# A change to a kernel

A Trainium2 kernel in raw Bass. Each change is traced through the code before it is run; then its result is given, and at the end why.

## The inputs

From the reference program:

~~~python
kernel_name = 'mk_vit_tower_d1_tok_img4096_r4_139fcb'
~~~

The reference program's inputs, by name, type and shape:

~~~text
x: float32 [16, 128, 64, 2]
L0_tok_log_dt: float32 [128]
L0_tok_B: float32 [128, 64, 2]
L0_tok_inv_A_real: float32 [128, 64]
L0_tok_A_imag: float32 [128, 64]
L0_attn_wq: float32 [1024, 1024]
L0_attn_wk: float32 [1024, 1024]
L0_attn_wv: float32 [1024, 1024]
L0_attn_wo: float32 [1024, 1024]
L0_ffn_qweight_t: int8 [1024, 1024]
L0_ffn_wscale: float32 [1024]
L0_ffn_bias: float32 [1024]
~~~

## The kernel

This version passes the check below. Parts that the changes do not touch are left out, as marked.

~~~python
from contextlib import ExitStack
import concourse.bass as bass
from concourse import mybir
F32 = mybir.dt.float32
F16 = mybir.dt.float16
BF16 = mybir.dt.bfloat16
I32 = mybir.dt.int32
I8 = mybir.dt.int8
ALU = mybir.AluOpType
ACT = mybir.ActivationFunctionType
AX_X = mybir.AxisListType.X
P = 128
# ... lines 13 to 41 left out
def vit_block(nc, x, log_dt, B, inv_A_real, A_imag, wq, wk, wv, wo, w8, wscale, bias, consts, out):
    NB, H, L = out.shape
# ... lines 44 to 47 left out
    HC = 8
    NCH = H // HC
    NS = P // NA
    assert (NB * NA, H, HEADS * HD, tuple(x.shape)) == (P, P, L, (2, P, H, NB))
    V, K, Q, O = range(4)
# ... lines 53 to 56 left out
    with ExitStack() as ctx:
        def sb(name, shape, dt=F32, c=ctx):
            return c.enter_context(nc.sbuf_tensor(name, shape, dt))
        def sem(name):
            return ctx.enter_context(nc.semaphore(name))
        def sems(name):
            return [sem(f"{name}0"), sem(f"{name}1")]
# ... lines 64 to 70 left out
        def both(halves, r):
            return halves.rearrange("p (f r n) -> p f r n", f=2, r=2)[:, :, r]
        def split(rows_):
            return rows_.rearrange("p (f n) -> p f n", f=2)
# ... lines 75 to 85 left out
        consts_in = sem("consts_in")
        wt = sb("wt", [P, 4, NA, 2, 2, HALF], F16)
        wf = sb("wf", [P, NA, L], BF16)
        kl = sb("kl", [P, L])
        xs = sb("xs", [P, 2, L], F16)
        xt = sb("xt", [P, 2, 2, 4, P], F16)
        vh = sb("vh", [P, HEADS, HD + 1], F16)
        vl = sb("vl", [P, HEADS, HD], F16)
        pj = ctx.enter_context(nc.psum_tensor("pj", [P, 2, HALF], F32))
        AHEAD = 2
        blocks = wt[:].rearrange("p m k f r n -> p (m k) (f r n)").bitcast(F32)
        mats = [wv, wk, wq, wo]
        w_in = [sem(f"w_in{j}") for j in range(4 * NA)]
        abs_rdy, abs_summed = sem("abs_rdy"), sem("abs_summed")
        scale_rdy, chain_w = sem("scale_rdy"), sem("chain_w")
        tile_scaled, tile_high, tile_low = sem("tile_scaled"), sem("tile_high"), sem("tile_low")
        k_stored = sems("k_stored")
        pch, sum1, sum2 = sem("pch"), sem("sum1"), sem("sum2")
        stats_rdy, root_rdy = sems("stats"), sems("root")
        rows_loaded, x_rdy, x_high, x_low = sem("rows_loaded"), sem("x_rdy"), sem("x_high"), sem("x_low")
        rows_turned, x_stored = sems("rows_turned"), sem("x_stored")
        v_half, last_turned = sem("v_half"), sem("last_turned")
        ones_set, v_full, v_high, v_low, v_stored = sem("ones_set"), sem("v_full"), sem("v_high"), sem("v_low"), sem("v_stored")
        def part_of(space, start, *dims):
            size = 1
            for d in dims:
                size *= d
            t = space[:, start:start + size]
            names = "abcd"[:len(dims)]
            if len(dims) > 1:
                t = t.rearrange(f"p ({' '.join(names)}) -> p {' '.join(names)}", **{c: d for c, d in zip(names[1:], dims[1:])})
            return t, start + size
        def staged(j):
            return blocks[:, j + AHEAD]
        SUM_ORDER = (V, O, K, Q)
        def scales_before(m):
            return SUM_ORDER.index(m)
        def power(dve, chain, allmx, ms):
            chain(dve.tensor_scalar(allmx, allmx, 1e-30, None, ALU.max))
            chain(dve.tensor_scalar(allmx.bitcast(I32), allmx.bitcast(I32), 0x7F800000, None, ALU.bitwise_and))
            chain(dve.reciprocal(wscl[:, ms], allmx))
            chain(dve.tensor_scalar(unscale[:, ms], allmx, 1.0 / W_TOP, None, ALU.mult))
            dve.tensor_scalar(wscl[:, ms], wscl[:, ms], W_TOP, None, ALU.mult).then_inc(scale_rdy, 1)
        def scaled_tile(j):
            return wscl[:, j // NA:j // NA + 1], wt[:, j // NA, j % NA]
        NEXT_LAST, LAST_ROWS = NCH - 2, NCH - 1
        def values_bank(n, hf):
            return ops[:, hf].rearrange("p k t -> p (k t)") if n == LAST_ROWS else pj[:, hf]
        def load_rows(sp, n, rows_):
            for parity in k_stored:
                sp.wait_ge(parity, 16 * (n + 1))
            if n == 0:
                sp.wait_ge(abs_rdy, 2 * NA)
            if n != LAST_ROWS:
# ... lines 140 to 146 stand in the diff
            if n == LAST_ROWS:
# ... lines 148 to 154 stand in the diff
                    else:
                        sp.wait_ge(v_full, 2 * n)
                sp.dma_start_transpose(turned[:, f].rearrange("p r k t -> p (r k) t"), hs_(halves, f, L)).then_inc(rows_turned[f], 16)
        def store_rows(sp, n, halves):
            sp.wait_ge(x_low, n + 1)
            sp.dma_start(x_dram.rearrange("h c n -> (h c) n")[P * n:P * n + P], halves).then_inc(x_stored, 16)
        def store_values(sp, n):
            sp.wait_ge(v_high, 2 * (n + 1))
            sp.wait_ge(v_low, 2 * (n + 1))
            sp.dma_start(vh_dram.rearrange("h c n -> (h c) n")[P * n:P * n + P], vh[:].rearrange("p j d -> p (j d)")).then_inc(v_stored, 16)
            sp.dma_start(vl_dram.rearrange("h c n -> (h c) n")[P * n:P * n + P], vl[:].rearrange("p j d -> p (j d)")).then_inc(v_stored, 16)
        def half_statistics(dve, n, which, src, hf):
            last = dve.bn_stats(st[:, which, 6 * hf:6 * hf + 6], hs_(src, hf))
            if hf:
                last.then_inc((sum1, sum2)[which], 1)
                dve.wait_ge((sum1, sum2)[which], n + 1)
                dve.bn_aggr(st[:, which, 12:14], st[:, which, 0:12]).then_inc(stats_rdy[which], 1)
        def normed(dve, n, which, dst, src):
            dve.wait_ge(root_rdy[which], n + 1)
            return dve.tensor_scalar(dst, src, st[:, which, 12:13], st[:, which, 19:20], ALU.subtract, ALU.mult)
        def rows_statistics(dve, n, rows_):
            dve.wait_ge(rows_loaded, 16 * (n + 1))
            for hf in range(2):
                half_statistics(dve, n, 0, rows_, hf)
        def rows_normed(dve, n, rows_):
            normed(dve, n, 0, rows_, rows_).then_inc(x_rdy, 1)
        roots = [0]
        def inverse_root(pool, n, which):
            pool.wait_ge(stats_rdy[which], n + 1)
            variance, root, half, poly = (st[:, which, c:c + 1] for c in (13, 16, 17, 18))
            shrink, top = ((minus_xhalf, x3halves), (minus_half, three_halves))[which]
            todo = ((variance, variance, eps, ALU.add), (root, variance, minus_half, ALU.pow),
                    (half, variance, shrink, ALU.mult), (poly, root, root, ALU.mult),
                    (poly, poly, half, ALU.mult), (poly, poly, top, ALU.add))
            for step in todo:
                pool.tensor_tensor(*step).then_inc(pch, 1)
                roots[0] += 1
                pool.wait_ge(pch, roots[0])
            pool.tensor_tensor(st[:, which, 19:20], root, poly, ALU.mult).then_inc(root_rdy[which], 1)
        def rows_high(act, n, rows_, halves):
            act.wait_ge(x_rdy, n + 1)
            if n == 0:
                act.wait_ge(abs_rdy, 2 * NA)
            elif n != LAST_ROWS:
                act.wait_ge(x_stored, 16 * n)
                for half in rows_turned:
                    act.wait_ge(half, 16 * n)
            act.activation(both(halves, 0), split(rows_), ACT.Copy).then_inc(x_high, 1)
        def rows_low(pool, n, rows_, halves):
            pool.wait_ge(x_high, n + 1)
            pool.tensor_tensor(both(halves, 1), split(rows_), both(halves, 0), ALU.subtract).then_inc(x_low, 1)
        def values_high(act, n, hf):
            act.wait_ge(v_full, 2 * n + hf + 1)
            need(act, v_stored, 32 * n)
            act.activation(vh[:, 16 * hf:16 * hf + 16, 0:HD], values_bank(n, hf).rearrange("p (j d) -> p j d", d=HD), ACT.Copy,
                           scale=V_SHIFT / X_SCALE).then_inc(v_high, 1)
        def values_low(dve, n, hf):
            dve.wait_ge(v_high, 2 * n + hf + 1)
            hh = slice(16 * hf, 16 * hf + 16)
            dve.scalar_tensor_tensor(out=vl[:, hh], in0=values_bank(n, hf).rearrange("p (j d) -> p j d", d=HD), scalar=V_SHIFT / X_SCALE,
                                     in1=vh[:, hh, 0:HD], op0=ALU.mult, op1=ALU.subtract).then_inc(v_low, 1)
# ... lines 216 to 222 left out
        def values(pe, n, turned, hf, ks=range(NA)):
# ... lines 224 to 233 left out
            return product(pe, V, hf, values_bank(n, hf), lambda k: turned[:, k // 4, 0, k % 4], lambda k: turned[:, k // 4, 1, k % 4], v_full, ks)
        def values_in_parts(pe, n, turned):
            for part in range(2):
                for hf in range(2):
                    last = values(pe, n, turned, hf, range(4 * part, 4 * part + 4))
                if part == 0:
                    last.then_inc(v_half, 1)
        xs_rows = xs[:].rearrange("p r n -> p (r n)")
        with ExitStack() as s12:
            def tb(name, shape, dt=F32):
                return s12.enter_context(nc.sbuf_tensor(name, shape, dt))
            PARTS = 4
            HP, CP = H // PARTS, NCH // PARTS
            GP = HC // 4
            U, W, PT, RT = range(4)
            xq = tb("xq", [P, 2, 2, 2 * HC, NB])
# ... lines 250 to 256 left out
            fa = tb("fa", [P, 2, HC, NB, NA])
            wide = wf[:].rearrange("p k n -> p (k n)").bitcast(F32)
            rest = blocks[:, O * NA + AHEAD:(O + 1) * NA].rearrange("p j n -> p (j n)")
            mags, at = part_of(wide, 0, 2, HC, NA, NS)
            mags2, at = part_of(wide, at, 2, HC, NA, NS)
            fb, at = part_of(rest, 0, 2, HC, NB, NA)
# ... lines 263 to 272 left out
            out_stages = [kl[:], xs[:].rearrange("p r n -> p (r n)").bitcast(F32), xt[:].rearrange("p f r k t -> p (f r k t)").bitcast(F32),
# ... lines 274 to 278 left out
            k_full, k_taken = sem("k_full"), sem("k_taken")
            out_in = w_in[O * NA:]
            params_in, ones_rdy = sem("params_in"), sem("ones_rdy")
            x_in = sems("x_in")
            chain_s = sem("chain_s")
            turn_rdy, small_rdy, small_sin, plain_rdy = sem("turn_rdy"), sem("small_rdy"), sem("small_sin"), sem("plain_rdy")
            expo_rdy, frac_rdy = sem("expo_rdy"), sem("frac_rdy")
            z0_rdy, zp_rdy, zr_rdy, z8_rdy = sem("z0_rdy"), sem("zp_rdy"), sem("zr_rdy"), sem("z8_rdy")
            half_sin = sem("half_sin")
            sin0, sinp_rdy, sinr_rdy, sin8 = sem("sin0"), sem("sinp_rdy"), sem("sinr_rdy"), sem("sin8")
            tables_rdy, tab_rdy = sem("tables_rdy"), sem("tab_rdy")
            pq_rdy, rs_rdy, f1_rdy, sum_rdy = sem("pq_rdy"), sem("rs_rdy"), sem("f1_rdy"), sem("sum_rdy")
            def col(n):
                return wk1[:, n]
            dt, er, dec, theta, frac, f16, f128 = (col(n) for n in range(6, 13))
            ai, first_b, second_b = par[:, 2], par[:, 3], par[:, 4]
            def hs(q):
                return slice(q * HC, (q + 1) * HC)
            def hp(p):
                return slice(p * HP, (p + 1) * HP)
            def tab(kind, p=None):
                return tabs[:, kind] if p is None else tabs[:, kind, hp(p)]
            def over_entries(t, p, n):
                return t[:, hp(p)].unsqueeze(2).to_broadcast([P, HP, n])
            def counts(n):
# ... lines 304 to 315 stand in the diff
                return pj[:, 0] if m == O else ps_m[:]
            block = s12.enter_context(nc.Block(no_gpsimd_drain=True))
            @block.sync
            def _(sp):
                sp.dma_start(par[:, 0], log_dt).then_inc(params_in, 16)
                sp.dma_start(par[:, 1], inv_A_real).then_inc(params_in, 16)
                sp.dma_start(par[:, 2], A_imag).then_inc(params_in, 16)
                sp.dma_start(par[:, 3:5], B.rearrange("t p h -> p t h")).then_inc(params_in, 16)
                sp.dma_start(cst[:], consts).then_inc(consts_in, 16)
                def matrix(m):
                    for j in range(m * NA, (m + 1) * NA):
                        sp.dma_start(staged(j), mats[m][(j % NA) * P:(j % NA + 1) * P, :]).then_inc(w_in[j], 16)
                def out_tile(n):
                    if n >= STAGES:
                        sp.wait_ge(abs_rdy, NA + n - STAGES + 1)
                    sp.dma_start(out_stages[n % STAGES], wo[n * P:(n + 1) * P, :]).then_inc(out_in[n], 16)
                def x_pair(e):
                    if e >= 2:
                        sp.wait_ge(f1_rdy, 4 * (e - 1))
                    for part in range(2):
                        sp.dma_start(xq[:, e % 2, part], x[part][:, 2 * HC * e:2 * HC * (e + 1)]).then_inc(x_in[e % 2], 16)
                matrix(V)
                x_pair(0)
                for n in range(STAGES):
                    out_tile(n)
                matrix(K)
                x_pair(1)
                for n in range(STAGES, NA):
                    out_tile(n)
                matrix(Q)
# ... lines 346 to 361 stand in the diff
            def _(pool):
                n = [0]
                def chain(ins):
                    n[0] += 1
                    ins.then_inc(chain_s, 1)
                    pool.wait_ge(chain_s, n[0])
                def fraction(out_, scale_):
                    chain(pool.tensor_scalar(out_, frac, scale_, None, ALU.mult))
                    chain(pool.tensor_scalar(par[:, 0], out_, ROUND, None, ALU.add))
                    chain(pool.tensor_scalar(par[:, 0], par[:, 0], ROUND, None, ALU.subtract))
                    pool.tensor_tensor(out_, out_, par[:, 0], ALU.subtract).then_inc(frac_rdy, 1)
                pool.memset(ones[:], 1.0).then_inc(ones_rdy, 1)
                pool.memset(vh[:, :, HD:HD + 1], 1.0).then_inc(ones_set, 1)
                pool.wait_ge(consts_in, 16)
                pool.wait_ge(params_in, 64)
                chain(pool.tensor_scalar(first_b, first_b, column(C_SIGN2), None, ALU.mult))
                chain(pool.tensor_scalar(second_b, second_b, 2.0, None, ALU.mult))
                pool.wait_ge(turn_rdy, 2)
                fraction(f16, 16.0)
                pool.wait_ge(frac_rdy, 1)
                fraction(f128, 128.0)
                pool.wait_ge(frac_rdy, 2)
                chain(pool.tensor_tensor(par[:, 0], er, er, ALU.mult))
                chain(pool.tensor_tensor(par[:, 1], ai, ai, ALU.mult))
                pool.tensor_tensor(col(15), par[:, 0], par[:, 1], ALU.add).then_inc(plain_rdy, 1)
                def lows(js):
                    for j in js:
                        _, dst = scaled_tile(j)
                        pool.wait_ge(tile_high, j + 1)
# ... lines 391 to 400 stand in the diff
                n = [0]
                def chain(ins):
                    n[0] += 1
                    ins.then_inc(chain_w, 1)
                    dve.wait_ge(chain_w, n[0])
                def stt(out_, in0, scalar, in1, op0, op1):
                    return dve.scalar_tensor_tensor(out=out_, in0=in0, scalar=scalar, in1=in1, op0=op0, op1=op1)
                def tt(out_, in0, in1, op):
                    return dve.tensor_tensor(out_, in0, in1, op)
                def first_angles(p):
                    chain(tt(ya, over_entries(frac, p, NS), counts(NS), ALU.mult))
                    chain(dve.tensor_scalar(ta, ya, ROUND, None, ALU.add))
                    stt(ya, ta, ROUND, ya, ALU.subtract, ALU.subtract).then_inc(z0_rdy, 1)
                def second_angles(p):
                    chain(tt(y1, over_entries(f16, p, NA), counts(NA), ALU.mult))
# ... lines 416 to 491 left out
                def scale(m):
                    dve.wait_ge(abs_summed, (scales_before(m) + 1) * NA)
                    chain(dve.tensor_reduce(allmx[:, m:m + 1], sum_bank(m), AX_X, ALU.max))
                    power(dve, chain, allmx[:, m:m + 1], slice(m, m + 1))
# ... lines 496 to 500 left out
                chain(dve.tensor_scalar(col(0), theta, 1.0 / TWO_PI, ROUND, ALU.mult, ALU.add))
                chain(dve.tensor_scalar(col(0), col(0), ROUND, None, ALU.subtract))
                for part in (PI2_HI, PI2_MID, PI2_LO):
                    chain(stt(theta, col(0), -part, theta, ALU.mult, ALU.add))
                dve.tensor_scalar(frac, theta, 1.0 / TWO_PI, None, ALU.mult).then_inc(turn_rdy, 1)
                dve.wait_ge(turn_rdy, 2)
                dve.wait_ge(consts_in, 16)
                first_angles(0)
                chain(dve.tensor_scalar(col(4), frac, ROUND, None, ALU.add))
                stt(col(3), col(4), ROUND, frac, ALU.subtract, ALU.subtract).then_inc(small_rdy, 1)
                decay_step()
                dve.wait_ge(frac_rdy, 1)
                second_angles(0)
                dve.wait_ge(frac_rdy, 2)
                block_angles(0)
                coefficients()
# ... lines 517 to 526 stand in the diff
                    if q >= 2:
                        dve.wait_ge(k_full, (q - 1) * GP)
                    tq = ps_t[:, q % 2, 0:4 * HC * NA].rearrange("p (t h e) -> p t h e", t=4, e=NA)
# ... lines 530 to 537 stand in the diff
                            dve.wait_ge(rs_rdy, q + 1)
# ... lines 539 to 554 stand in the diff
                            first_angles(p + 1)
                            second_angles(p + 1)
                            block_angles(p + 1)
                        if q % CP == 1:
# ... lines 559 to 568 stand in the diff
                    for n in ns:
                        j = SUMMED_TILES[n]
                        if j // NA == O:
                            act.wait_ge(out_in[j % NA], 16)
                        else:
                            act.wait_ge(w_in[j], 16)
                        if n >= 2:
                            act.wait_ge(abs_summed, n - 1)
                        tile = out_stages[j % NA % STAGES] if j // NA == O else staged(j)
                        act.activation(ring[:, n % 2], tile, ACT.Abs).then_inc(abs_rdy, 1)
                def copied(q):
                    act.wait_ge(tables_rdy, q // CP + 1)
                    if q >= 2:
                        act.wait_ge(f1_rdy, 2 * (q - 1))
                    act.activation(ps_t[:, q % 2, 0:4 * HC * NA].rearrange("p (t n) -> p t n", t=4),
                                   tabs[:, :, hs(q)].rearrange("p t h e -> p t (h e)"), ACT.Copy).then_inc(tab_rdy, 1)
# ... lines 585 to 615 left out
                    act.activation(y8, y8, ACT.Sin, scale=-SIN_SCALE).then_inc(sin8, 1)
                absolutes(range(4))
                act.wait_ge(turn_rdy, 1)
                for e, entries, step in ((stab, NS, 1.0), (tab(PT), NA, 16.0), (tab(U), NA, 128.0)):
                    for k in range(entries):
                        last = act.activation(e[:, :, k], dec, ACT.Exp, scale=step * k)
                    last.then_inc(expo_rdy, 1)
                act.wait_ge(small_rdy, 1)
                act.activation(col(4), col(3), ACT.Sin, scale=-SIN_SCALE).then_inc(small_sin, 1)
                act.activation(col(5), col(3), ACT.Sin, scale=-0.5 * SIN_SCALE).then_inc(small_sin, 1)
                act.wait_ge(consts_in, 16)
                sines(0)
                absolutes(range(4, NA + STAGES))
                copied(0)
                copied(1)
                absolutes(range(NA + STAGES, EARLY_ABS))
# ... lines 632 to 663 stand in the diff
                    for n in ns:
                        j = SUMMED_TILES[n]
                        if n >= 2 * NA and n % NA == 0:
                            pe.wait_ge(scale_rdy, n // NA)
                        pe.wait_ge(abs_rdy, n + 1)
                        for hf in range(2):
                            last = pe.matmul(sum_bank(j // NA), ones[:], ring[:, n % 2, hf * HALF:(hf + 1) * HALF],
                                             start=(j % NA, hf) == (0, 0), stop=(j % NA, hf) == (NA - 1, 1))
                        last.then_inc(abs_summed, 1)
# ... lines 673 to 680 stand in the diff
                        g = (q * HC + h) // 4
                        if h % 4 == 0 and g >= 3:
                            pe.wait_ge(k_taken, g - 2)
                        o = ps_k[:, g % 3, h % 4]
                        for f in (fa, fb):
                            last = pe.matmul(o, f[:, q % 2, h].rearrange("p c a -> p (c a)"), mags[:, q % 2, h].rearrange("p s t -> p (s t)"),
                                             start=f is fa, stop=f is fb)
                        if h % 4 == 3:
# ... lines 689 to 694 stand in the diff
        qr = sb("qr", [P, 2, HALF])
        qs = sb("qs", [P, 2, 2, HALF], F16)
        qt, kt = sb("qt", [P, 2, 2, 4, P], F16), sb("kt", [P, 2, 2, 4, P], F16)
        pr = sb("pr", [P, 2, 4, P])
        o = sb("o", [P, HEADS, HD])
        osp = sb("osp", [P, 2, 2, HALF], F16)
        ot = sb("ot", [P, 2, 2, 4, P], F16)
        q8t = sb("q8t", [P, NA, P], BF16)
        wsc, bia = sb("wsc", [P, L]), sb("bia", [P, L])
        negmax = sb("negmax", [P, WAVES, 4])
        rden = sb("rden", [P, 2, 4])
        coef = sb("coef", [P, 5])
        quant = sb("quant", [P, 3])
        last_scale_of_ffn = sb("last_scale_of_ffn", [P, 1])[:]
        pt = wt[:, V, 1:4].rearrange("p b f r n -> p b (f r n)")[:, :, 0:2 * 4 * P].rearrange("p b (r j t) -> p b r j t", r=2, t=P)
        psp = wt[:, V, 4:7].rearrange("p b f r n -> p b (f r n)")[:, :, 0:2 * 4 * P].rearrange("p b (r n) -> p b r n", r=2)
        last_ot = wt[:, V, 7].rearrange("p f r n -> p (f r n)").rearrange("p (f r k t) -> p f r k t", f=2, r=2, t=P)
        last_rows_out = wt[:, Q, 0].rearrange("p f r n -> p (f r n)").bitcast(F32)
# ... lines 713 to 715 left out
        rows_in, coef_rdy = sem("rows_in"), sem("coef_rdy")
        h_in, stored = sems("h_in"), sems("stored")
        dch = sem("dch")
        masked, den_rdy = sem("masked"), sem("den_rdy")
        x_turned = sems("x_turned")
        q_full, q_sin, q_rot = sem("q_full"), sem("q_sin"), sem("q_rot")
        q_high, q_low, q_turned = sem("q_high"), sem("q_low"), sem("q_turned")
        k_full3, k_sin, k_rot = sem("k_full3"), sem("k_sin"), sem("k_rot")
        k_high, k_low, k_turned = sem("k_high"), sem("k_low"), sem("k_turned")
        v_in = sems("v_in")
        s_full, max_found, max_taken, p_rdy = sem("s_full"), sem("max_found"), sem("max_taken"), sem("p_rdy")
        ph_rdy, pl_rdy = sem("ph_rdy"), sem("pl_rdy")
        p_turned = [sem(f"p_turned{b}") for b in range(3)]
        pv_full, o_normed = sem("pv_full"), sem("o_normed")
        o_high, o_low, o_turned = sem("o_high"), sem("o_low"), sems("o_turned")
        op_full, op_taken = sem("op_full"), sem("op_taken")
        x2_rdy, hbias_rdy, q8_rdy, q8_turned = sem("x2_rdy"), sem("hbias_rdy"), sem("q8_rdy"), sem("q8_turned")
        f_full, f_taken, out_rdy = sem("f_full"), sem("f_taken"), sem("out_rdy")
        last_q8, last_q8_turned = sems("last_q8"), sems("last_q8_turned")
        last_out, ffn_scale_rdy = sems("last_out"), sem("ffn_scale_rdy")
# ... lines 736 to 750 left out
        xts = [xs_rows.rearrange("p (f r k t) -> p f r k t", f=2, r=2, t=P), xt[:]]
        last_rows, last_halves = o[:].rearrange("p h d -> p (h d)"), qs[:].rearrange("p a r n -> p (a r n)")
        w8_words = [t[:].bitcast(I32).rearrange("p (k c) -> p k c", c=L // 4) for t in (hb, tmp)]
        w8_in, w8_rdy = sem("w8_in"), sem("w8_rdy")
        out_high, out_low = sem("out_high"), sem("out_low")
        W_OUT = range(O * NA, (O + 1) * NA)
# ... lines 757 to 760 left out
        def _(sp):
            def load_residual(b):
                if b == 0:
                    sp.wait_ge(w8_rdy, 4)
                elif b == 1:
                    sp.wait_ge(x_low, NEXT_LAST + 1)
# ... lines 767 to 774 left out
            def normed_turned(b):
                if b == 0:
                    sp.wait_ge(x_stored, 16 * NCH)
                    for half in rows_turned:
                        sp.wait_ge(half, 16 * (NEXT_LAST + 1))
                elif b == 1:
                    sp.wait_ge(v_full, 2 * NCH)
# ... lines 782 to 784 left out
            def load_values(b, hf):
                if b == 0:
                    sp.wait_ge(v_stored, 32 * NCH)
# ... lines 788 to 810 left out
                if b < LAST:
                    need(sp, op_full, 2 * b)
                sp.dma_start_transpose(turned_outputs(b)[:, hf].rearrange("p r k t -> p (r k) t"),
                                       osp[:, hf].rearrange("p r n -> p (r n)")).then_inc(o_turned[hf], 16)
            def quantised_turned(b):
                sp.wait_ge(q8_rdy, b + 1)
                need(sp, f_full, 2 * b)
                sp.dma_start_transpose(q8t[:], q8).then_inc(q8_turned, 16)
            def last_quantised_turned(hf):
                sp.wait_ge(last_q8[hf], 1)
                sp.wait_ge(f_full, 2 * LAST)
                sp.dma_start_transpose(q8t[:, 4 * hf:4 * hf + 4], hs_(q8, hf)).then_inc(last_q8_turned[hf], 16)
            def last_stored(hf):
                sp.wait_ge(last_out[hf], 1)
                sp.dma_start(hs_(out[LAST], hf), hs_(stream(LAST), hf)).then_inc(stored[LAST % 2], 16)
# ... lines 826 to 832 stand in the diff
            turn_rows(sp, LAST_ROWS, xt[:], last_halves)
            store_rows(sp, LAST_ROWS, last_halves)
            normed_turned(0)
            store_values(sp, NEXT_LAST)
            for n, words in enumerate(w8_words):
                sp.dma_start(words, w8.rearrange("(k p) n -> p k n", p=P)[:, 4 * n:4 * n + 4]).then_inc(w8_in, 16)
            load_out(W_OUT[0:2])
            queries_turned(0, 0)
            keys_turned(0, 0)
            store_values(sp, LAST_ROWS)
            normed_turned(1)
            for hf in range(2):
                load_values(0, hf)
            for w in range(2):
                probabilities_turned(0, w)
# ... lines 848 to 921 left out
        def _(pool):
# ... lines 923 to 943 left out
            inverse_root(pool, NEXT_LAST, 0)
            rows_low(pool, NEXT_LAST, kl[:], xs_rows)
            inverse_root(pool, LAST_ROWS, 0)
            rows_low(pool, LAST_ROWS, last_rows, last_halves)
# ... lines 948 to 966 left out
            for i in range(1, LAST):
                for w in range(WAVES):
# ... lines 969 to 974 left out
                    if w == 7 and i < LAST - 1:
                        inverse_root(pool, i - 1, 1)
# ... lines 977 to 985 left out
            inverse_root(pool, LAST - 2, 1)
# ... lines 987 to 998 left out
            inverse_root(pool, LAST - 1, 1)
            outputs_low(LAST, 1)
            add_bias(LAST - 1)
            inverse_root(pool, LAST, 1)
            add_bias(LAST)
        @block.vector
        def _(dve):
# ... lines 1006 to 1072 left out
                    dve.wait_ge(rows_in, 32)
                dve.wait_ge(f_full, n)
                dve.scalar_tensor_tensor(out=product_, in0=ffn_bank(b, hf), scalar=factor, in1=hs_(wsc, hf),
                                         op0=ALU.mult, op1=ALU.mult).then_inc(f_taken, 1)
                dve.wait_ge(f_taken, n)
                if place == 0:
                    dve.wait_ge(hbias_rdy, b + 1)
                last = dve.tensor_tensor(hs_(stream(b), hf), hs_(stream(b), hf), product_, ALU.add)
                if b == LAST:
                    last.then_inc(last_out[hf], 1)
                elif place == 1:
                    last.then_inc(out_rdy, 1)
            def out_lows(js):
                for j in js:
                    dve.wait_ge(out_high, j % NA + 1)
                    dve.scalar_tensor_tensor(out=wt[:, O, j % NA, :, 1], in0=out_staged(j).rearrange("p (f n) -> p f n", f=2),
# ... lines 1089 to 1094 stand in the diff
                                      ALU.mult, ALU.mult).then_inc(coef_rdy, 1)
            dve.tensor_scalar(coef[:, 4:5], unscale[:, V:V + 1], unscale[:, O:O + 1], 1.0 / V_SHIFT,
                              ALU.mult, ALU.mult).then_inc(coef_rdy, 1)
            dve.wait_ge(coef_rdy, 5)
            rows_normed(dve, NEXT_LAST, kl[:])
            rows_statistics(dve, LAST_ROWS, last_rows)
            values_low(dve, NCH - 3, 0)
            rows_normed(dve, LAST_ROWS, last_rows)
            values_low(dve, NCH - 3, 1)
            for hf in range(2):
                values_low(dve, NEXT_LAST, hf)
            values_low(dve, LAST_ROWS, 0)
            queries_rotated(0, 0)
            keys_rotated(0, 0)
            values_low(dve, LAST_ROWS, 1)
            for w in range(3):
# ... lines 1111 to 1201 left out
        def _(act):
# ... lines 1203 to 1225 left out
                need(act, pl_rdy, g - 1)
                for j in range(4):
                    last = act.activation(pr[:, g % 2, j], sc[:, w % 4, j], ACT.Exp, bias=negmax[:, w, j:j + 1])
                last.then_inc(p_rdy, 1)
                act.wait_ge(p_rdy, g + 1)
                need(act, p_turned[g % 3], 16 * (g // 3))
                act.activation(psp[:, g % 3, 0], pr[:, g % 2].rearrange("p j t -> p (j t)"), ACT.Copy).then_inc(ph_rdy, 1)
            def outputs_high(b, hf):
                act.wait_ge(o_normed, WAVES * b + 4 * hf + 4)
                need(act, o_turned[hf], 16 * b)
                act.activation(osp[:, hf, 0], hs_(o[:].rearrange("p h d -> p (h d)"), hf), ACT.Copy).then_inc(o_high, 1)
            def out_highs(js):
                for j in js:
                    act.wait_ge(w_in[j], 32)
                    if j % NA >= AHEAD:
# ... lines 1241 to 1246 stand in the diff
            rows_high(act, LAST_ROWS, last_rows, last_halves)
            for hf in range(2):
                values_high(act, NEXT_LAST, hf)
            values_high(act, LAST_ROWS, 0)
            act.wait_ge(coef_rdy, 5)
            queries_sine(0, 0)
            queries_high(0, 0)
            keys_sine(0, 0)
            keys_high(0, 0)
            values_high(act, LAST_ROWS, 1)
            probabilities(0, 0)
            queries_sine(0, 1)
            probabilities(0, 1)
            queries_high(0, 1)
            probabilities(0, 2)
# ... lines 1262 to 1317 left out
        def _(pe):
            def queries(b, hf, ks=range(NA)):
                pe.wait_ge(x_turned[b % 2], 16 * (b // 2 + 1))
                product(pe, Q, hf, pj[:, 0], lambda k: xts[b % 2][:, k // 4, 0, k % 4], lambda k: xts[b % 2][:, k // 4, 1, k % 4], q_full, ks)
            def keys(b, hf, ks=range(NA)):
                product(pe, K, hf, pj[:, 1], lambda k: xts[b % 2][:, k // 4, 0, k % 4], lambda k: xts[b % 2][:, k // 4, 1, k % 4], k_full3, ks)
            def projected(b, hf, ks=range(NA)):
# ... lines 1325 to 1329 left out
                product(pe, O, hf, projected_bank(b, hf), lambda k: turned_outputs(b)[:, k // 4, 0, k % 4],
                        lambda k: turned_outputs(b)[:, k // 4, 1, k % 4], op_full, ks)
            def scores(b, hf):
# ... lines 1333 to 1335 left out
                for c in range(4):
                    for n, (qp, kp) in enumerate(((0, 0), (0, 1), (1, 0))):
                        for r in range(4):
                            g = slice(HD * r, HD * r + HD)
# ... lines 1340 to 1362 left out
            for hf in range(2):
                values(pe, NCH - 3, xt, hf)
# ... lines 1365 to 1367 left out
            values(pe, LAST_ROWS, xt, 0)
# ... lines 1369 to 1372 left out
            values(pe, LAST_ROWS, xt, 1)
# ... lines 1374 to 1381 left out
            pe.wait_ge(v_low, 2 * NCH)
# ... lines 1383 to 1530 left out
~~~

## The check

Each version is built for the chip and then run in the instruction-level simulator with its race detector on. The run must end, and the outputs must be finite and agree with the reference within bounds. A version can fail by a data race, a semaphore race, a deadlock, NaN or inf, wrong values, a read of memory that it has not written, or a refusal by the build. The simulator fills memory that was never written with NaN and refuses most reads of bytes that still belong to an earlier tile. The race detector takes semaphore waits and drains, with what follows from them, as order. Queue order serves between TensorE's matmuls and transposes, except in the row-tile case below; on another engine it does not order a compute instruction's write after an earlier compute instruction's read, whatever the distance. It also counts as data races, when nothing orders them, two engines on one PSUM bank and 32-partition quadrant, reads included; two matmuls from different row tiles of one tiling mode into one bank and quadrant; and two Pool instructions in which different Q7 cores both read or both write the same 16 partitions, the cores being counted from each operand's start partition. A wait on an engine's compute instruction covers its earlier compute instructions. Most reads of SBUF or PSUM bytes last written under another tensor's name are refused, padding included.

## Change 1, to the kernel above

~~~diff
--- before.py
+++ after.py
@@ -140,7 +140,7 @@
                 need(sp, x_low, n - 1)
             src = k_dram.rearrange("h (c a) s -> (h c) (a s)", a=NA)
             sp.dma_start(rows_, src[P * n:P * n + P]).then_inc(rows_loaded, 16)
-        def turn_rows(sp, n, turned, halves):
+        def turn_rows(sp, n, turned, halves, fs=range(2)):
             sp.wait_ge(x_low, n + 1)
             if n == 0:
                 sp.wait_ge(abs_rdy, 2 * NA)
@@ -148,7 +148,7 @@
                 sp.wait_ge(v_full, 2 * (n - 1))
                 sp.dma_start_transpose(turned.rearrange("p f r k t -> p (f r k) t"), halves).then_inc(last_turned, 16)
                 return
-            for f in range(2):
+            for f in fs:
                 if 0 < n < NEXT_LAST:
                     if f == 0:
                         sp.wait_ge(v_half, n)
@@ -304,12 +304,12 @@
                 return count[:, 0:n].unsqueeze(1).to_broadcast([P, HP, n])
             SUMMED_TILES = [m * NA + k for m in SUM_ORDER for k in range(NA)]
             EARLY_ABS = 2 * NA
-            ABS_AT = {2: (16, 17), 3: (18, 19), 4: (20, 21), 5: (22, 23),
+            ABS_AT = {3: (16, 17), 4: (18, 19), 5: (20, 21), 6: (22, 23),
                       7: (24, 25), 8: (26, 27), 9: (28, 29), 10: (30, 31)}
             FIRST_HALVES = (0, 1)
             HALVES_AT = {0: (2, 3, 4), 1: (5, 6, 7), 8: (8, 9), 9: (10, 11), 10: (12, 13), 11: (14, 15),
                          12: (16, 17), 13: (18, 19), 14: (20, 21), 15: (22, 23)}
-            SCALED_AT = {2: O, 7: K, 11: Q}
+            SCALED_AT = {3: O, 7: K, 11: Q}
             def rows_of(n):
                 return (kl, kl2)[n % 2][:]
             def sum_bank(m):
@@ -346,16 +346,22 @@
                 def group_stored(g):
                     sp.wait_ge(k_taken, g + 1)
                     sp.dma_start(k_dram[4 * g:4 * g + 4].rearrange("h r s -> r h s"), kst[:, g % 2]).then_inc(k_stored[g % 2], 16)
-                for q in range(NCH):
-                    if q >= 1:
+                for q in range(NCH + 1):
+                    if q in (1, 2):
                         load_rows(sp, q - 1, rows_of(q - 1))
-                    if q >= 2:
-                        turn_rows(sp, q - 2, xt[:], xs_rows)
-                        store_rows(sp, q - 2, xs_rows)
+                    if q >= 4:
+                        load_rows(sp, q - 2, rows_of(q - 2))
+                        turn_rows(sp, q - 3, xt[:], xs_rows, range(2) if q < NCH else range(1))
+                        store_rows(sp, q - 3, xs_rows)
+                    if q == NCH:
+                        break
                     group_stored(2 * q)
-                    if q >= 3:
-                        store_values(sp, q - 3)
+                    if q >= 4:
+                        store_values(sp, q - 4)
                     group_stored(2 * q + 1)
+                    if q == 3:
+                        turn_rows(sp, 0, xt[:], xs_rows)
+                        store_rows(sp, 0, xs_rows)
                     if q >= 2 and q % 2 == 0 and q + 2 < NCH:
                         x_pair(q // 2 + 1)
             @block.gpsimd
@@ -391,10 +397,10 @@
                         pool.tensor_tensor(dst[:, :, 1], staged(j).rearrange("p (f n) -> p f n", f=2), dst[:, :, 0],
                                            ALU.subtract).then_inc(tile_low, 1)
                 lows(FIRST_HALVES)
-                for q in range(NCH):
-                    if q >= 2:
-                        inverse_root(pool, q - 2, 0)
-                        rows_low(pool, q - 2, rows_of(q - 2), xs_rows)
+                for q in range(NCH + 1):
+                    if q >= 3:
+                        inverse_root(pool, q - 3, 0)
+                        rows_low(pool, q - 3, rows_of(q - 3), xs_rows)
                     lows(HALVES_AT.get(q, ()))
             @block.vector
             def _(dve):
@@ -517,10 +523,8 @@
                 step_tables(0)
                 block_tables(0)
                 scale(V)
-                for q in range(NCH):
-                    p, e, within = q // CP, q // 2, slice(q % 2 * HC, (q % 2 + 1) * HC)
-                    if q >= 3:
-                        rows_statistics(dve, q - 2, rows_of(q - 2))
+                def factors(q):
+                    e, within = q // 2, slice(q % 2 * HC, (q % 2 + 1) * HC)
                     if q % 2 == 0:
                         dve.wait_ge(x_in[e % 2], 32 * (e // 2 + 1))
                     dve.wait_ge(tab_rdy, q + 1)
@@ -530,8 +534,8 @@
                     for m, own, kind, done in ((mags, qtab, PT, pq_rdy), (mags2, stab, RT, rs_rdy)):
                         tt(m[:, q % 2], tq[:, kind].unsqueeze(3).to_broadcast([P, HC, NA, NS]),
                            own[:, hs(q)].unsqueeze(2).to_broadcast([P, HC, NA, NS]), ALU.mult).then_inc(done, 1)
-                    if q >= 3:
-                        rows_normed(dve, q - 2, rows_of(q - 2))
+                    if q >= 4:
+                        rows_normed(dve, q - 3, rows_of(q - 3))
                     for f, part, kind in ((fa, 0, U), (fb, 1, W)):
                         if f is fb:
                             dve.wait_ge(pq_rdy, q + 1)
@@ -539,16 +543,21 @@
                             tt(mags[:, q % 2], mags[:, q % 2], mags2[:, q % 2], ALU.add).then_inc(sum_rdy, 1)
                         tt(f[:, q % 2], tq[:, kind].unsqueeze(2).to_broadcast([P, HC, NB, NA]),
                            xq[:, e % 2, part, within].unsqueeze(3).to_broadcast([P, HC, NB, NA]), ALU.mult).then_inc(f1_rdy, 1)
-                    if q == 3:
+                for q in range(NCH):
+                    p = q // CP
+                    if q >= 4:
+                        rows_statistics(dve, q - 3, rows_of(q - 3))
+                    if q == 4:
                         step_tables(1)
                         block_tables(1)
-                    if q >= 3:
-                        values_low(dve, q - 3, 0)
-                    if q == 2:
+                    factors(q)
+                    if q >= 4:
+                        values_low(dve, q - 4, 0)
+                    if q == 3:
+                        rows_statistics(dve, 0, rows_of(0))
                         first_angles(1)
-                        rows_statistics(dve, 0, rows_of(0))
+                        rows_normed(dve, 0, rows_of(0))
                         second_angles(1)
-                        rows_normed(dve, 0, rows_of(0))
                         block_angles(1)
                     if p in (1, 2):
                         if q % CP == 0:
@@ -559,10 +568,13 @@
                             step_tables(p + 1)
                         if q % CP == 2:
                             block_tables(p + 1)
-                    if q >= 3:
-                        values_low(dve, q - 3, 1)
+                    if q >= 4:
+                        values_low(dve, q - 4, 1)
                     if q in SCALED_AT:
                         scale(SCALED_AT[q])
+                rows_statistics(dve, NCH - 3, rows_of(NCH - 3))
+                rows_normed(dve, NCH - 3, rows_of(NCH - 3))
+                values_low(dve, NCH - 4, 0)
             @block.scalar
             def _(act):
                 def absolutes(ns):
@@ -632,32 +644,35 @@
                 highs(FIRST_HALVES)
                 for q in range(NCH):
                     tiles = HALVES_AT.get(q, ())
-                    if q >= 3:
-                        rows_high(act, q - 2, rows_of(q - 2), xs_rows)
-                    if q == 3:
+                    if q >= 4:
+                        rows_high(act, q - 3, rows_of(q - 3), xs_rows)
+                    if q == 4:
                         act.wait_ge(ones_set, 1)
-                    if q >= 3:
-                        values_high(act, q - 3, 0)
+                    if q >= 4:
+                        values_high(act, q - 4, 0)
                         highs(tiles)
-                        values_high(act, q - 3, 1)
+                        values_high(act, q - 4, 1)
                     evacuate(2 * q)
                     if q in (0, 1):
                         copied(q + 2)
                     if q == 0:
                         highs(tiles[0:1])
                     if q == 3:
-                        copied(4)
-                    if q >= 3 and q + 2 < NCH:
+                        rows_high(act, 0, rows_of(0), xs_rows)
+                    if q >= 4 and q + 2 < NCH:
                         copied(q + 2)
                     evacuate(2 * q + 1)
                     if q < 2:
                         highs(tiles[1 - q:])
-                    if q == 2:
-                        rows_high(act, 0, rows_of(0), xs_rows)
+                    if q == 3:
                         sines(1)
+                        copied(4)
+                        copied(5)
                     if q % CP == 0 and 0 < q // CP < PARTS - 1:
                         sines(q // CP + 1)
                     absolutes(ABS_AT.get(q, ()))
+                rows_high(act, NCH - 3, rows_of(NCH - 3), xs_rows)
+                values_high(act, NCH - 4, 0)
             @block.tensor
             def _(pe):
                 def sums(ns):
@@ -673,8 +688,8 @@
                 pe.wait_ge(ones_rdy, 1)
                 sums(range(EARLY_ABS))
                 for q in range(NCH):
-                    if q >= 3:
-                        values_in_parts(pe, q - 3, xt)
+                    if q >= 4:
+                        values_in_parts(pe, q - 4, xt)
                     pe.wait_ge(f1_rdy, 2 * (q + 1))
                     pe.wait_ge(sum_rdy, q + 1)
                     for h in range(HC):
@@ -689,6 +704,7 @@
                             last.then_inc(k_full, 1)
                         if h == 3 and q:
                             sums(ABS_AT.get(q - 1, ()))
+                values_in_parts(pe, NCH - 4, xt)
         hb = sb("hb", [P, L])
         tmp = sb("tmp", [P, L])
         sinp = sb("sinp", [P, HALF])
@@ -826,7 +842,9 @@
             def load_out(js):
                 for j in js:
                     sp.dma_start(out_staged(j), wo[(j % NA) * P:(j % NA + 1) * P, :]).then_inc(w_in[j], 16)
+            turn_rows(sp, NCH - 3, xt[:], xs_rows, range(1, 2))
             load_rows(sp, LAST_ROWS, last_rows)
+            store_values(sp, NCH - 4)
             turn_rows(sp, NEXT_LAST, ot[:], xs_rows)
             store_rows(sp, NEXT_LAST, xs_rows)
             store_values(sp, NCH - 3)
@@ -1089,6 +1107,7 @@
                                              scalar=wscl[:, O:O + 1], in1=wt[:, O, j % NA, :, 0],
                                              op0=ALU.mult, op1=ALU.subtract).then_inc(out_low, 1)
             rows_statistics(dve, NEXT_LAST, kl[:])
+            values_low(dve, NCH - 4, 1)
             for n, (m, sc_) in enumerate(((Q, HD ** -0.5 / X_SCALE), (K, 1.0 / X_SCALE))):
                 for r, t in enumerate((cosine, sine)):
                     dve.tensor_scalar(coef[:, 2 * n + r:2 * n + r + 1], t, unscale[:, m:m + 1], sc_,
@@ -1241,6 +1260,7 @@
                         act.wait_ge(out_low, j % NA - AHEAD + 1)
                     act.activation(wt[:, O, j % NA, :, 0], out_staged(j).rearrange("p (f n) -> p f n", f=2), ACT.Copy,
                                    scale=wscl[:, O:O + 1]).then_inc(out_high, 1)
+            values_high(act, NCH - 4, 1)
             rows_high(act, NEXT_LAST, kl[:], xs_rows)
             for hf in range(2):
                 values_high(act, NCH - 3, hf)
~~~

### Trace

1. The hunks, in order.
- `turn_rows` takes `fs`, so the two transposes of a chunk can be split.
- `ABS_AT` and `SCALED_AT`: K tiles 16–23 move to q=3..6, and scale(O) moves to q=3.
- SP: load is n=q-2 from q=4, turn/store n=q-3, values n=q-4, with an extra trip at q=NCH.
- Pool: `inverse_root`/`rows_low` for q-3, plus one trip.
- DVE: `factors(q)` is split out, with rows q-3 and values q-4; angles(1) move to q=3, tables(1) to the start of q=4, and there is a tail.
- ACT: the same lag; `copied(4)`, `copied(5)` and `sines(1)` sit at q=3, with a tail.
- PE: values q-4, with a tail.
- Second block: turn 13 f=1, values store 12, and low/high of (12, hf 1).

2. Constants. `HALVES_AT` ends at 15, and part tests use CP=4 and PARTS=4. This gives NCH=16, GP=2, NEXT_LAST=14, LAST_ROWS=15.

3. Chunk coverage on SP.
- Loads: 0 and 1 at q=1,2, then 2..14 at q=4..16, then 15 in block two.
- Turns and stores: 0 at the end of q=3, 1..12 at q=4..15, 13 at q=16 (f=0 and the store). Turn 13 f=1 opens block two, and 14 and 15 follow.
- Values stores: 0..11 at q=4..15, then 12, 13, 14, 15.
Each chunk appears once. `rows_turned[1]` reaches 240 after chunk 14, as `normed_turned` requires.

4. Coverage elsewhere. DVE does statistics 0 at q=3, 1..12 at q=4..15, and 13 in the tail. Values low covers 0..11, then (12,0) in the tail and (12,1) in block two. ACT matches this exactly, Pool does 0..13, and PE does values 0..11 and then 12. `v_high` and `v_low` each reach 25 and then 26, in the order their waits name.

5. Does the start deadlock?
- At q=3 DVE `factors(3)` needs tab_rdy 4, given by `copied(3)` at ACT q=1. Statistics 0 then needs rows_loaded 16, from SP q=1.
- Pool gives root 1, DVE gives x_rdy 1, and ACT `rows_high(0)` runs between evacuate(6) and evacuate(7).
- SP group_stored(7) follows evacuate(7), and only then comes turn 0. evacuate(7) needs PE q=3, which needs factors(3) and k_taken up to 5, from evacuations before q=3.
No cycle.

6. Are the tables ready? `copied(4)` waits tables_rdy 2 and f1_rdy 6; `copied(5)` waits f1_rdy 8. factors(0..3) give 8. Tables(1) are made at the start of DVE q=4, before `factors(4)`, which waits tab_rdy 5. The angles for `sines(1)` were issued in DVE q=3. If the tables had stayed after `factors(4)`, this would have locked; the new place closes it. At q=4 `copied(6)` needs f1_rdy 10, from factors(4), which uses the other PSUM slot.

7. Middle trip, q=7.
- SP loads 5 (x_low >= 4), then turns 4, needing x_low 5, v_half 4 and v_full 8.
- PE q=7 runs values(3), whose rows were turned at SP q=6. ACT `rows_high(4)` needs x_stored 64 and rows_turned 64, also from SP q=6. ACT `values_high(3,0)` needs v_stored 96, from values 2 at SP q=6.
Everything points backwards or forward through DVE, which needs k_full 12 from PE q=5.

8. Absolute sums. `scale(K)` at the end of DVE q=7 waits abs_summed 24. Tiles 22,23 come from ACT at the end of q=6 and are summed on PE at q=7, h=3. Before h=3 PE needs factors(7), already issued, and k_taken 12, from ACT q=5. PE n=16 is at q=4 and waits scale_rdy 2, given by the end of DVE q=3. Q tiles from n=24 at PE q=8 wait scale_rdy 3, which K at q=7 gives. Could O sums and values collide in pj[:,0]? The scale still follows chunk 0's normalisation and values still come one trip later; the lines of `values` that order chunk 0 against scale(O) are left out and unchanged.

9. Can k_stored be met by the wrong increment? `load_rows(q-2)` waits 16(q-1) per parity while q stores per parity have been issued. Store g goes out after k_taken g+1, and evacuate(g) rewrites `kst[:, g % 2]`, so it must follow store g-2. The evacuate body is left out. With that order the later increments start only after the earlier 16 are complete, so the hazard of two DMAs in flight on one semaphore, which the Trainium skill's DMA page describes, does not arise here.

10. rows_loaded. Load n+1 may be issued before load n is known to have landed, since it requires only x_low n. The old schedule placed load 1 with the same condition (k_stored 32, no x_low) before any enforced wait on load 0. The distance allowed by `need(sp, x_low, n - 1)` is unchanged, so the move creates no new overlap of increments.

11. Row buffers. Load 2 into kl needs x_low >= 1: Pool has read chunk 0 after ACT did. Load 14 into kl needs x_low >= 13, so chunk 12 is finished. kl2 holds chunk 13, and DVE, ACT and Pool finish with it inside block one. kl and xs outlive the block.

12. Statistics reuse on DVE. Queue order does not protect a write after a read. `rows_normed(0)` reads columns 12 and 19. The next `bn_aggr` writes 12:14 only after waiting sum1, which covers that normalisation; `bn_stats` writes 0:12 only. Pool's reads end before root_rdy. Closed for the tail (12 to 13) too.

13. End of block one. Statistics 13 needs rows_loaded 224, from SP q=15. `rows_high(13)` needs x_stored 208 and turned 208, also SP q=15. `values_high(12,0)` needs v_stored 384 from store 11 and v_full 25 from the PE tail. SP turn 13 f=0 needs v_half 13, given by PE part 0. All reachable.

14. Block two. Turn 13 f=1 waits v_full 26, so xt half 1 is no longer read. Store 12 waits v_high 26 and v_low 26: ACT issues `values_high(12,1)` first, and DVE issues its low half after statistics 14, whose load was already issued. `rows_high(14)` then waits for both turned halves at 224 and x_stored 224. `values_high(13,0)` waits v_stored 416, satisfied by store 12, which SP issues before waiting for x_low 15. Turn 15 into xt waits v_full 28. No cycle.

15. Weighing. No fault follows from the printed lines. The riskiest new access is the xt half 1 transpose of chunk 13 across the block border, closed by `sp.wait_ge(v_full, 2 * n)` and by `rows_high(14)` waiting for both `rows_turned`. What remains is the unseen bodies of `values`, `evacuate` and the tables. The forecast is a pass.

Verdict before the run: it passes the check (chance of passing: 80 in 100).

### Result

The version failed with a semaphore race.

~~~text
SemaphoreRace: SP (I-153) increments semaphore 149:rows_loaded from 48 to 64 and is not ordered after DVE (I-1007)'s wait for it >= 48, which can be met by SP (I-131) (incremented it to 48) and also by this update: on hardware the wait may pass after either.
~~~

## Trying a fix

Load 3 raises `rows_loaded` from 48 to 64; DVE's wait for 48 is statistics 2. Load 3's printed waits are `k_stored` 64 and `x_low` 2. Neither follows statistics 2. In the kernel before, groups 6 and 7, behind `k_stored` 64, were issued after load 2, so the strongly ordered semaphore writes of the Trainium skill's DMA page likely put load 2's increments first. `load_rows(sp, q - 2, ...)` moves load 2 behind both groups, so their completion says nothing of it; step 10 missed this. Load 15 has the same gap: groups 30 and 31 now precede load 14. A repair can order each load's increments after the previous load's. Waiting on `rows_loaded` inside `load_rows` does so for every call, across the block border too; a larger `k_stored` count could not serve load 15.

~~~diff
--- before.py
+++ after.py
@@ -140,4 +140,6 @@
                 need(sp, x_low, n - 1)
             src = k_dram.rearrange("h (c a) s -> (h c) (a s)", a=NA)
+            if n:
+                sp.wait_ge(rows_loaded, 16 * n)
             sp.dma_start(rows_, src[P * n:P * n + P]).then_inc(rows_loaded, 16)
         def turn_rows(sp, n, turned, halves, fs=range(2)):
~~~

Each load now starts only after all earlier ones have landed, so 64 comes after the increments that made 48, and 256 after those that made 240. The awaited load is already issued and depends on nothing later, so no cycle arises. The remaining risk is a second fault in the shifted schedule, chiefly `k_stored`, whose waits now trail the issued stores and rest on the unseen `evacuate`, or in the chunks that cross the block border. Chance of passing: 80 in 100.

The patched version passed the check.

The run confirms the repair under the race detector; the patched version was not run on a chip. The patch cures the fault: every load after the first follows the landing of the one before, at the block border too. It gives up any overlap of two row loads, and SP's later DMAs wait behind that landing. The first try's "printed waits" are those inside `load_rows`; SP has also waited for `k_taken` 10 and `v_low` 2 by then, and neither follows statistics 2. One semaphore for each row buffer would be another repair, since a load into a buffer already waits for `x_low` of the chunk that used it before.

## Why change 1 failed

An increment that a wait for at least a count did not count is safe when ordered after that wait or after the increments it counted. Before the change each load waited for K stores issued behind the previous load, which the checker likely counted as covering it. The Trainium skill's DMA page gives the hazard: two in-flight DMAs on one semaphore can fill the count before the first has landed. By that page a chip could compute statistics on stale rows.

The trace in hindsight. Step 10 went wrong. It says the distance allowed by `need(sp, x_low, n - 1)` "is unchanged, so the move creates no new overlap of increments". Only that wait was compared; the `k_stored` wait beside it kept its threshold while the loads of chunks 2 to 14 moved one trip later. Its remark that old load 1 came "before any enforced wait on load 0" overlooks the same wait: `k_stored` 32 covers groups 2 and 3, issued after load 0.

Step 9 cited the hazard of two DMAs on one semaphore but applied it only to `k_stored`. Steps 7 and 13 traced reachability, which does not test this race. Step 6 says that `factors(4)` "uses the other PSUM slot", but by `q % 2` it reads slot 0 of `ps_t`, the slot that `copied(6)` writes; its wait count is right, so this slip did not decide the result. Step 15's "No fault follows from the printed lines" is false: it ranked the xt transpose as riskiest and never weighed `rows_loaded`.

To carry over. When a pipelined DMA load moves by a trip, check for each pair of successive loads on one semaphore, where a wait counts the earlier but not the later, that the later issue follows the earlier one's wait or completion. An unchanged wait threshold may now name work issued before the earlier load.
